# A change to a kernel

A Trainium2 kernel in raw Bass. Each change is traced through the code before it is run; then its result is given, and at the end why.

## The inputs

The reference program's inputs, by name, type and shape:

~~~text
x: float32 [50000, 96]
src: int32 [50000]
dst: int32 [50000]
edge_attr_32: float32 [50000, 32]
L0_gnn_W: float32 [96, 96]
L0_gnn_b: float32 [96]
L1_gnn_W1_msg: float32 [96, 96]
L1_gnn_W1_edge: float32 [32, 96]
L1_gnn_W1_root: float32 [96, 96]
L1_gnn_b1: float32 [96]
L1_gnn_W2_msg: float32 [96, 96]
L1_gnn_W2_edge: float32 [32, 96]
L1_gnn_W2_root: float32 [96, 96]
L1_gnn_b2: float32 [96]
L2_gnn_W: float32 [96, 96]
L2_gnn_b: float32 [96]
L3_gnn_W: float32 [96, 96]
L3_gnn_att_src: float32 [96]
L3_gnn_att_dst: float32 [96]
L3_gnn_bias: float32 [96]
~~~

## The kernel

This version passes the check below. Parts that the changes do not touch are left out, as marked.

~~~python
import numpy as np
import concourse.bass as bass
from concourse import mybir
from contextlib import ExitStack
F32 = mybir.dt.float32
I32 = mybir.dt.int32
F16 = mybir.dt.float16
ALU = mybir.AluOpType
ACT = mybir.ActivationFunctionType
D = 96
DE = 32
Q = 8
# ... lines 13 to 31 left out
LEAK = 0.01
# ... lines 33 to 55 left out
def width(c):
    return STARTS[c + 1] - STARTS[c]
def span(c):
    return slice(STARTS[c], STARTS[c + 1])
def part_of(table, c):
    if c < NL:
        return table[0:EP, :].rearrange("(p k) d -> p k d", p=128)[:, span(c), :]
    return table[EP:TR, :].rearrange("(p k) d -> p k d", k=1)
def sums_of(hist, c):
    return hist.rearrange("(p k) d -> p k d", p=128)[:, span(c), :]
# ... lines 66 to 98 left out
def clear(sp, sems):
# ... lines 100 to 102 left out
    for first, last in zip(firsts, lasts):
        sp.sem_clear(range(first, last + 1))
def turn(pe, psum, tile_of, n, ident):
    for q in range(n):
        last = pe.transpose(psum[0:D, q * 128:(q + 1) * 128], tile_of(q), ident[:, :])
    return last
# ... lines 109 to 120 left out
def norm_stats(dve, tile_of, n, st, mv, u, done):
# ... lines 122 to 124 left out
    for q in range(n):
        last = dve.bn_aggr(mv[:, u, q, :], st[:, q, :])
    last.then_inc(done, 1)
# ... lines 128 to 130 left out
def norm_apply(act, tile_of, out_of, rstd, shift, u, n):
    for q in range(n):
        last = act.activation(out_of(q), tile_of(q), ACT.Identity, bias=shift[:, u, q:q + 1],
                              scale=rstd[:, u, q:q + 1])
    return last
def segment_kernel(nc, x, src_k, dst_ext, dst_before, starts, edge_k, W0, b0, W1m, W1e, W1r, b1, W2m, W2e, W2r, b2,
                   Wg, bg, Wa, att, ba, out):
    ctx = ExitStack()
    with ctx:
# ... lines 140 to 156 left out
        k.before = sb("before", [128, 128])
# ... lines 158 to 168 left out
        k.lastok = sb("lastok", [128, K])
# ... lines 170 to 173 left out
        k.through = sb("through", [D, 128])
# ... lines 175 to 182 left out
        k.O = sb("O", [128, K + 1, D])
# ... lines 184 to 194 left out
def numbering(nc, k, stage, src_k, dst_ext, x, xraw):
    EXACT = 3
    ctx = ExitStack()
    with ctx:
# ... lines 199 to 206 left out
        last = sb("last", [128, K])
# ... lines 208 to 301 left out
        def _(dve):
# ... lines 303 to 308 left out
            dve.tensor_scalar(last[:, :], k.next_same[:, :], -1.0, 1.0, ALU.mult, ALU.add)
            dve.drain()
            dve.tensor_tensor_scan(upto[:, :], last[:, :], last[:, :], 0.0, ALU.add, ALU.max)\
               .then_inc(totals, 1)
            dve.drain()
            dve.tensor_tensor(lasts[:, :], upto[:, :], last[:, :], ALU.subtract)
            dve.tensor_copy(lasti[:, :], last[:, :])
# ... lines 316 to 324 left out
            dve.scalar_tensor_tensor(hi[:, :], hi[:, :], 1.0, last[:, :], ALU.add, ALU.mult)
# ... lines 326 to 410 left out
def entry(nc, k, stage, x, dst_before, starts, xs):
# ... lines 412 to 420 left out
    with ctx:
# ... lines 422 to 440 left out
        after = sb("after", [128, 128])
# ... lines 442 to 451 left out
        spare = k.O[:, HELD_BACK * Q:LATE * Q, :].rearrange("p a b -> p (a b)")
        turned_hi = k.O[:, LATE * Q:K, :].rearrange("p a b -> p (a b)")[:, 0:TILES * 64].bitcast(F16)
        halves = lambda at, n: spare[:, at // 2:(at + n) // 2].bitcast(F16)
        width = 2 * HOT * KP
# ... lines 456 to 462 left out
        psS, psA, psB, psI, psC, psT = ps("psS"), ps("psA"), ps("psB"), ps("psI"), ps("psC"), ps("psT")
# ... lines 464 to 514 left out
        def _(pool):
# ... lines 516 to 519 left out
            for c in range(LATE):
# ... lines 521 to 525 left out
                for q in range(tiles(c)):
                    at = cols(c).start + q
                    pool.indirect_dma_start(k.O[:, at, :], None, x,
# ... lines 529 to 531 left out
        def _(dve):
# ... lines 533 to 559 left out
            dve.tensor_tensor(k.lastok[:, :], t[:, 0:K], k.dead[:, :], ALU.subtract)
# ... lines 561 to 663 left out
        def _(act):
            act.wait_ge(keyed, 1)
            for c in range(NHOT + 1):
# ... lines 667 to 677 left out
                if c < GROUPS:
                    act.wait_ge(src_turned, c + 1)
                    act.activation(turned_hi[:, c * HOT * 128:(c + 1) * HOT * 128], psT[:, :], ACT.Copy)\
# ... lines 681 to 693 left out
        def _(pe):
            for c in range(NHOT + 1):
                u, n = c % 2, hots(c)
                first, final = c == 0, c == NHOT
                if c < NHOT:
                    pe.wait_ge(s_hot, c + 1)
                    if c < GROUPS:
# ... lines 701 to 704 left out
                        for q in range(n):
                            turned = pe.matmul(psT[:, q * 128:(q + 1) * 128], hot_s_hi[:, u, q, :], ident_16[:, :],
# ... lines 707 to 732 left out
def layer0(nc, k, stage, old, x, xraw, xs, hist, t1, r1, W0, b0, Wm, Wr, b):
# ... lines 734 to 736 left out
    with ctx:
# ... lines 738 to 748 left out
        F = sb("F", [128, 1, YW])
        inv = sb("inv", [128, 4, Q])
# ... lines 751 to 758 left out
        N = psN[:, :].rearrange("p (q d) -> p q d", q=Q)
        P = psP[:, :].rearrange("p (b d) -> p b d", b=4)
# ... lines 761 to 823 left out
        def _(pool):
            for c in range(LATE, NCH + 1):
                for q in range(tiles(c)):
                    at = cols(c).start + q
                    pool.indirect_dma_start(k.O[:, at, :], None, x,
# ... lines 829 to 847 left out
        def _(dve):
# ... lines 849 to 851 left out
            def chain(c):
                S = tile(c)
                if c < RAW:
                    dve.wait_ge(raw_in[c % SLOTS], 16 * (c // SLOTS + 1))
                    dve.memset(S[:, :, COUNT:YW], 1.0)
                    dve.tensor_tensor(S[:, :, 0:D], S[:, :, 0:D],
                                      k.raw_factor[:, span(c)].unsqueeze(2).to_broadcast([128, Q, D]), ALU.mult)
                else:
                    dve.wait_ge(gathered.of(c), gathered.by(c))
                    dve.tensor_copy(k.src[:, span(c)], S[:, :, ROW])
# ... lines 862 to 876 left out
            def join(c):
                u, n, v = c % 2, width(c), inv[:, c % 4, 0:width(c)]
                block = STARTS[c] // Q if c < NL else NCH
                if c == NL or STARTS[c] % Q == 0:
# ... lines 881 to 885 left out
                    for q in range(0, tiles(block), 2):
                        a, n2 = cols(block).start + q, min(2, tiles(block) - q)
                        dve.tensor_tensor(k.O[:, a:a + n2, :], k.O[:, a:a + n2, :],
# ... lines 889 to 892 left out
                if c < NL:
                    dve.tensor_tensor(v, v, k.lastok[:, span(c)], ALU.mult)
                    dve.drain()
                dve.wait_ge(mixed, c + 1)
                for q in range(n):
                    at = STARTS[c] + q
                    last = dve.scalar_tensor_tensor(k.O[:, at, :], N[:, q, 0:D], inv[:, c % 4, q:q + 1],
                                                    k.O[:, at, :], ALU.mult, ALU.add)
                last.then_inc(joined, 1)
                dve.drain()
                norm_stats(dve, lambda q: k.O[:, STARTS[c] + q, :], n, st, mv, u, measured)
# ... lines 904 to 925 left out
        def _(act):
            def count(c):
# ... lines 928 to 930 left out
                act.activation(inv[:, c % 4, 0:width(c)], tile(c)[:, :, COUNT], ACT.Sqrt).then_inc(counted, 1)
# ... lines 932 to 935 left out
            def apply(c):
                act.wait_ge(factored, c + 1)
                own = lambda q: k.O[:, STARTS[c] + q, :]
# ... lines 939 to 946 left out
            def take(c):
# ... lines 948 to 951 left out
                if width(c) > 1:
                    to = tr_out[:, u, :, :].rearrange("p (b q) d -> p b (q d)", b=4)
                    for a in range(0, width(c) // 2, 2):
                        z = min(a + 2, width(c) // 2)
                        last = act.activation(to[:, a:z, :], P[:, a:z, 0:4 * D], ACT.Copy)
                    last.then_inc(taken, 1)
# ... lines 958 to 974 left out
        def _(pe):
# ... lines 976 to 985 left out
            def turn_x(c, i):
                pe.wait_ge(normed, c + 1)
                turn_half(c, i, psX, lambda q: k.O[:, STARTS[c] + q, :], copied_x, turned_x)
            def mix(c):
# ... lines 990 to 992 left out
                for q in range(width(c)):
                    last = pe.matmul(N[:, q, 0:D], sT[:, c % 2, q * 128:(q + 1) * 128], w0[:, :], start=True, stop=True)
                last.then_inc(mixed, 1)
            def multiply(c):
# ... lines 997 to 999 left out
                for q in range(width(c)):
                    last = pe.matmul(P[:, q // 2, q % 2 * 2 * D:(q % 2 + 1) * 2 * D],
                                     xT[:, c % 2, q * 128:(q + 1) * 128], w[:, :], start=True, stop=True)
                last.then_inc(multiplied, 1)
# ... lines 1004 to 1017 left out
def layer1(nc, k, stage, old, name, table, root_rows, hist, edge_k, We, to, node):
# ... lines 1019 to 1023 left out
    with ctx:
# ... lines 1025 to 1032 left out
        F = sb("F", [128, 1, D])
        R = sb("R", [128, HELD, Q, D])
# ... lines 1035 to 1037 left out
        if first:
# ... lines 1039 to 1042 left out
            psT, psP = ps("psT", 2), ps("psP", 4)
            P = psP[:, :].rearrange("p (q d) -> p q d", q=Q)
# ... lines 1045 to 1147 left out
        def _(dve):
# ... lines 1149 to 1187 left out
            def join(c):
# ... lines 1189 to 1192 left out
                if c < NL:
                    for q in range(n):
                        at = STARTS[c] + q
                        last = dve.scalar_tensor_tensor(R[:, s, q, :], tile(c)[:, q, :], k.lastok[:, at:at + 1],
                                                        R[:, s, q, :], ALU.mult, ALU.add)
                else:
                    last = dve.tensor_tensor(r, F[:, :, :], r, ALU.add)
                dve.drain()
                if first:
                    for q in range(n):
                        last = dve.scalar_tensor_tensor(r[:, q, :], r[:, q, :], LEAK, r[:, q, :], ALU.mult, ALU.max)
                    last.then_inc(joined, 1)
                else:
                    dve.scalar_tensor_tensor(leaked[:, 0:n, :], r, LEAK, r, ALU.mult, ALU.max).then_inc(joined, 1)
                    dve.drain()
                    dve.tensor_tensor(k.O[:, span(c), :], k.O[:, span(c), :], leaked[:, 0:n, :], ALU.add)
                    dve.drain()
                    norm_stats(dve, lambda q: k.O[:, STARTS[c] + q, :], n, st, mv, c % 2, measured)
# ... lines 1211 to 1238 left out
        def _(act):
# ... lines 1240 to 1242 left out
            def copy(c):
# ... lines 1244 to 1246 left out
                act.activation(xT[0:D, 0:width(c) * 128], psT[0:D, 0:width(c) * 128], ACT.Copy).then_inc(copied, 1)
# ... lines 1248 to 1260 left out
            def apply(c):
                u, n = c % 2, width(c)
                act.wait_ge(factored, c + 1)
                own = lambda q: k.O[:, STARTS[c] + q, :]
# ... lines 1265 to 1268 left out
                act.activation(m[:, 0:n, :], k.O[:, span(c), :], ACT.Relu).then_inc(relued, 1)
# ... lines 1270 to 1281 left out
                    apply(t - 1)
        @block.tensor
        def _(pe):
            pe.wait_ge(weights, 16 * PACK + 48 if first else 16 * PACK)
            pe.wait_ge(ready, 1)
            def edges(c):
                if first:
                    if 1 <= c < NCH:
                        pe.wait_ge(added, c)
                else:
                    if WAYS <= c < NCH:
                        pe.wait_ge(chained, c - WAYS + 1)
                    pe.wait_ge(gathered.of(c), gathered.by(c))
                for a in range(0, width(c), 4):
                    n, at = min(4, width(c) - a), STARTS[c] % Q + a
                    if not first:
                        pe.matmul(V(c)[:, a:a + n, :], k.ident[:, :], tile(c)[:, a:a + n, :], start=True, stop=False,
                                  skip_group_check=True)
                    pe.wait_ge(edge_in[at // 4], 16 * (STARTS[c] // Q + 1))
                    mine = we[:, at % PACK * D:(at % PACK + n) * D].rearrange("p (q d) -> p q d", q=n)
                    pe.matmul(V(c)[:, a:a + n, :], edge[:, at // PACK, :], mine,
                              start=first, stop=True, skip_group_check=not first).then_inc(edged, 1)
            def close():
                pe.wait_ge(chained, NL)
                pe.transpose(psE[0][0:D, 0:128], tile(NL - 1)[:, width(NL - 1) - 1, :], k.ident[:, :]).then_inc(ends_turned, 1)
                pe.wait_ge(ends_chained, 1)
                pe.transpose(psE[0][:, 512:512 + D], chain_out[:, 0:128], k.ident[0:D, 0:D]).then_inc(carried, 1)
            def turn_rows(c):
                pe.wait_ge(joined, c + 1)
                if c >= 1:
                    pe.wait_ge(copied, c)
                turn(pe, psT, lambda q: R[:, c % HELD, q, :], width(c), k.ident).then_inc(turned, 1)
            def multiply(c):
                pe.wait_ge(copied, c + 1)
                if c >= 1:
                    pe.wait_ge(taken_r, c)
                for q in range(width(c)):
                    last = pe.matmul(P[:, q, 0:2 * D], xT[:, q * 128:(q + 1) * 128], w[:, :], start=True, stop=True)
                last.then_inc(multiplied, 1)
            edges(0)
            for t in range(LAST + 1):
                if first and t >= 1:
                    multiply(t - 1)
                for c in entering(t + 1):
                    edges(c)
                if t == NL:
                    close()
                if first and t < NL + 1:
                    turn_rows(t)
def layer2(nc, k, stage, old, table, hist, t4, Wg, bg, Wa, att, ba):
    SLOTS = 3
    W2 = 2 * D
    ctx = ExitStack()
    with ctx:
        def sb(name, shape, dt=F32):
            return ctx.enter_context(nc.sbuf_tensor("l2_" + name, shape, dt))
        def ps(name, banks):
            return ctx.enter_context(nc.psum_tensor("l2_" + name, [128, banks * 512], F32))
        def sem(name):
            return stage.sem("l2_" + name)
        wg = sb("wg", [D + 1, D])
        w4 = sb("w4", [D + 1, D + 2])
        waT = sb("waT", [D, D])
        att_in = sb("att_in", [D, 2])
        G = sb("G", [128, SLOTS, Q, W2])
        F = sb("F", [128, 1, W2])
        inv = sb("inv", [128, 2, Q, D])
        vT = sb("vT", [D + 1, Q * 128])
        xT = sb("xT", [D + 1, Q * 128])
        st = sb("st", [128, Q, 6])
        mv = sb("mv", [128, 2, Q, 2])
        lg = sb("lg", [128, 2, Q])
        rstd = sb("rstd", [128, 2, Q])
        shift = sb("shift", [128, 2, Q])
        t_out = sb("t_out", [128, 2, Q, D + 2])
        carry = sb("carry", [128, W2])
        psT, psX, psN, psP = ps("psT", 2), ps("psX", 2), ps("psN", 2), ps("psP", 2)
        N = psN[:, :].rearrange("p (q d) -> p q d", q=Q)
        W4 = D + 2
        PACK = 5
# ... lines 1362 to 1367 stand in the diff
        ready = sem("ready")
        set_up = sem("set_up")
        widened = sem("widened")
        gathered = Landed(k, "l2", SLOTS)
        kept = [sem(f"kept{s}") for s in range(SLOTS)]
        headed = k.sem("l2_headed")
        chained = sem("chained")
        linked = sem("linked")
        carried = sem("carried")
        copied = sem("copied")
        inverted = sem("inverted")
        joined = sem("joined")
        turned_v = sem("turned_v")
        copied_v = sem("copied_v")
        mixed = sem("mixed")
        added = sem("added")
        measured = sem("measured")
        rooted = sem("rooted")
        factored = sem("factored")
        normed = sem("normed")
        turned_x = sem("turned_x")
        copied_x = sem("copied_x")
        multiplied = sem("multiplied")
        taken = sem("taken")
        taken_own = sem("taken_own")
        stored = [sem(f"stored{u}") for u in range(2)]
        tile = lambda c: place(G, c) if c < NL else F[:, :, :]
        LATE = 0
        LAST = NL + LATE + 5
        block = ctx.enter_context(nc.Block())
        @block.sync
        def _(sp):
            clear(sp, old.sems)
            sp.dma_start(wg[0:D, :], Wg).then_inc(weights, 16)
            sp.dma_start(wg[D:D + 1, :], bg).then_inc(weights, 16)
            sp.dma_start(w4[0:D, 0:D], Wa).then_inc(weights, 16)
            sp.dma_start(att_in[:, :], att).then_inc(weights, 16)
            sp.wait_ge(ready, 1)
            sp.dma_start(w4[D:D + 1, 0:D], ba).then_inc(weights, 16)
            for t in range(LAST + 1):
                if t < NCH - 1:
                    sp.wait_ge(chained, t + 1)
                    sp.dma_start(sums_of(hist, t), tile(t)).then_inc(kept[t % SLOTS], 16)
                for c in due(t - 4, LATE):
                    u, n = c % 2, width(c)
                    sp.wait_ge(taken, c + 1)
                    sp.dma_start(part_of(t4, c), t_out[:, u, 0:n, :]).then_inc(stored[u], 16)
            for u in range(2):
                sp.wait_ge(stored[u], 16 * rounds(NL + 1, u, 2))
        @block.gpsimd
        def _(pool):
            for c in range(NL):
                s = c % SLOTS
                if SLOTS <= c < NCH:
                    pool.wait_ge(joined, c - SLOTS + 1)
                    pool.wait_ge(chained, c - SLOTS + 2)
                    pool.wait_ge(kept[s], 16 * (c // SLOTS))
                for q in range(width(c)):
                    at = STARTS[c] + q
                    pool.indirect_dma_start(tile(c)[:, q, :], None, table,
                                            bass.IndirectOffsetOnAxis(k.src[:, at:at + 1], 0))\
                        .then_inc(gathered.of(c), 16)
            for s in range(SLOTS):
                pool.wait_ge(kept[s], 16 * kept_before(s, SLOTS))
            pool.indirect_dma_start(F[:, 0, :], None, hist, bass.IndirectOffsetOnAxis(k.hrow[:, 0:1], 0))\
                .then_inc(headed, 16)
        @block.vector
        def _(dve):
            dve.memset(w4[D:D + 1, :], 0.0).then_inc(ready, 1)
            dve.memset(vT[D:D + 1, :], 1.0)
            dve.memset(xT[D:D + 1, :], 1.0).then_inc(ready, 1)
            dve.wait_ge(set_up, 1)
            dve.tensor_copy(waT[:, :], psT[0:D, 0:D]).then_inc(widened, 1)
            dve.wait_ge(set_up, 2)
            dve.tensor_copy(w4[0:D, D:D + 2], psX[0:D, 0:2]).then_inc(widened, 1)
            def chain(c):
                S = tile(c)
                dve.wait_ge(gathered.of(c), gathered.by(c))
                dve.drain()
                for q in range(width(c)):
                    at = STARTS[c] + q
                    if at:
                        if q and at > 1:
                            dve.wait_ge(linked, links(c, q - 1))
                        before = S[:, q - 1, :] if q else tile(c - 1)[:, width(c - 1) - 1, :]
                        done = dve.scalar_tensor_tensor(S[:, q, :], before, k.cont[:, at:at + 1], S[:, q, :],
                                                        ALU.mult, ALU.add)
                        done.then_inc(linked if q < width(c) - 1 else chained, 1)
            def close():
                dve.wait_ge(carried, 1)
                dve.tensor_copy(carry[:, :], sums).then_inc(copied, 1)
                dve.wait_ge(headed, 16)
# ... lines 1460 to 1479 stand in the diff
                dve.wait_ge(mixed, c + 1)
                dve.tensor_tensor(k.O[:, span(c), :], k.O[:, span(c), :], N[:, 0:n, 0:D], ALU.add).then_inc(added, 1)
            def measure(c):
                u, n = c % 2, width(c)
                dve.drain()
                norm_stats(dve, lambda q: k.O[:, STARTS[c] + q, :], n, st, mv, u, measured)
            def factors(c):
                dve.wait_ge(rooted, c + 1)
                norm_shift(dve, mv, rstd, shift, c % 2, width(c), factored)
            def take_own(c):
                dve.wait_ge(taken, c + 1)
                dve.tensor_copy(k.own[:, span(c), :], t_out[:, c % 2, 0:width(c), D:D + 2]).then_inc(taken_own, 1)
            for t in range(LAST + 1):
                for c in due(t - 1, LATE):
                    divide(c)
                for c in due(t - 3, LATE):
                    factors(c)
                for c in due(t - 1, LATE):
                    join(c)
                for c in due(t - 5, LATE):
                    take_own(c)
                for c in due(t - 2, LATE):
                    add(c)
                if t == NCH + 1:
                    close()
                for c in entering(t):
                    chain(c)
                for c in due(t - 2, LATE):
                    measure(c)
# ... lines 1509 to 1519 stand in the diff
            def copy_v(c):
                act.wait_ge(turned_v, c + 1)
                if c >= 1:
                    act.wait_ge(mixed, c)
                act.activation(vT[0:D, 0:width(c) * 128], psT[0:D, 0:width(c) * 128], ACT.Copy).then_inc(copied_v, 1)
            def root(c):
                u, n = c % 2, width(c)
                act.wait_ge(measured, c + 1)
                act.activation(lg[:, u, 0:n], mv[:, u, 0:n, 1], ACT.Ln, bias=k.eps[:, :])
                act.drain()
                act.activation(rstd[:, u, 0:n], lg[:, u, 0:n], ACT.Exp, scale=-0.5).then_inc(rooted, 1)
            def apply(c):
                act.wait_ge(factored, c + 1)
                own = lambda q: k.O[:, STARTS[c] + q, :]
                norm_apply(act, own, own, rstd, shift, c % 2, width(c)).then_inc(normed, 1)
            def copy_x(c):
                act.wait_ge(turned_x, c + 1)
                if c >= 1:
                    act.wait_ge(multiplied, c)
                act.activation(xT[0:D, 0:width(c) * 128], psX[0:D, 0:width(c) * 128], ACT.Copy).then_inc(copied_x, 1)
            def take(c):
                u, n = c % 2, width(c)
                act.wait_ge(multiplied, c + 1)
                if c >= 2:
                    act.wait_ge(stored[u], 16 * (c // 2))
                    act.wait_ge(taken_own, c - 1)
                for a, z, P in parts(n):
                    last = act.activation(t_out[:, u, a:z, :], P[:, 0:z - a, :], ACT.Copy)
                last.then_inc(taken, 1)
            act.preload_act_table_set("natural_log_exp_and_others")
            act.wait_ge(ready, 2)
            for t in range(LAST + 1):
                for c in due(t - 3, LATE):
                    apply(c)
                for c in due(t - 4, LATE):
                    take(c)
                for c in due(t - 1, LATE):
                    copy_v(c)
                for c in due(t - 3, LATE):
                    copy_x(c)
                for c in due(t, LATE):
                    invert(c)
                for c in due(t - 2, LATE):
                    root(c)
        @block.tensor
        def _(pe):
            pe.wait_ge(weights, 80)
            pe.wait_ge(ready, 2)
            pe.transpose(psT[0:D, 0:D], w4[0:D, 0:D], k.ident[0:D, 0:D]).then_inc(set_up, 1)
            pe.wait_ge(widened, 1)
            pe.matmul(psX[0:D, 0:2], waT[:, :], att_in[:, :], start=True, stop=True).then_inc(set_up, 1)
            pe.wait_ge(widened, 2)
            def turn_v(c):
                pe.wait_ge(joined, c + 1)
                if c >= 1:
                    pe.wait_ge(copied_v, c)
                turn(pe, psT, lambda q: inv[:, c % 2, q, :], width(c), k.ident).then_inc(turned_v, 1)
            def mix(c):
                pe.wait_ge(copied_v, c + 1)
                if c >= 1:
                    pe.wait_ge(added, c)
                for q in range(width(c)):
                    last = pe.matmul(N[:, q, 0:D], vT[:, q * 128:(q + 1) * 128], wg[:, :], start=True, stop=True)
                last.then_inc(mixed, 1)
            def turn_x(c):
                pe.wait_ge(normed, c + 1)
                if c >= 1:
                    pe.wait_ge(copied_x, c)
                turn(pe, psX, lambda q: k.O[:, STARTS[c] + q, :], width(c), k.ident).then_inc(turned_x, 1)
            def multiply(c):
                pe.wait_ge(copied_x, c + 1)
                if c >= 1:
                    pe.wait_ge(taken, c)
                for a, z, P in parts(width(c)):
                    for q in range(a, z):
                        last = pe.matmul(P[:, q - a, :], xT[:, q * 128:(q + 1) * 128], w4[:, :],
                                         start=True, stop=True)
                last.then_inc(multiplied, 1)
            for t in range(LAST + 1):
                for c in due(t - 4, LATE):
# ... lines 1600 to 1610 left out
def layer3(nc, k, stage, t4, hist, out):
# ... lines 1612 to 1615 left out
    with ctx:
# ... lines 1617 to 1623 left out
        F = sb("F", [128, 1, YW])
# ... lines 1625 to 1651 left out
        psB = ctx.enter_context(nc.psum_tensor("l3_psB", [128, 1024], F32))
# ... lines 1653 to 1695 left out
        def _(pool):
# ... lines 1697 to 1712 left out
            def scatter(c):
                u = c % 2
                pool.wait_ge(normed, c + 1)
                for q in range(width(c)):
                    at = STARTS[c] + q
                    pool.indirect_dma_start(out, bass.IndirectOffsetOnAxis(k.nidx[:, at:at + 1], 0),
                                            k.O[:, at, :], None, bounds_check=NP - 1,
# ... lines 1720 to 1730 left out
        def _(dve):
# ... lines 1732 to 1735 left out
            dve.tensor_tensor(to_score[:, :], k.own[:, 0:K, 1], k.lastok[:, :], ALU.mult)
            dve.tensor_scalar(not_last[:, :], k.lastok[:, :], -1.0, BIG, ALU.add, ALU.mult)
# ... lines 1738 to 1747 left out
            def score(c):
# ... lines 1749 to 1754 left out
                dve.tensor_tensor(e[:, 0:n], S[:, :, SCORE], to_score[:, span(c)], ALU.add)
# ... lines 1756 to 1758 left out
                dve.tensor_tensor_scan(now, k.restart[:, span(c)], e[:, 0:n], top[:, at:at + 1], ALU.add, ALU.max)
# ... lines 1760 to 1762 left out
                dve.tensor_tensor(dd[:, u, 2, 0:n], now, not_last[:, span(c)], ALU.add)
# ... lines 1764 to 1766 left out
                dve.tensor_tensor(dd[:, u, 0, 0:n], dd[:, u, 0, 0:n], k.restart[:, span(c)], ALU.add)
                compare(c)
            def compare(c):
                u, n = c % 2, width(c)
                dve.tensor_tensor(mx[:, u, 0:n], dd[:, u, 2, 0:n], own_score[:, span(c)], ALU.max)
                dve.drain()
                dve.tensor_tensor(dd[:, u, 2, 0:n], dd[:, u, 2, 0:n], mx[:, u, 0:n], ALU.subtract)
                dve.tensor_tensor(dd[:, u, 3, 0:n], own_score[:, span(c)], mx[:, u, 0:n], ALU.subtract)\
# ... lines 1775 to 1844 left out
            def measure(c):
                u, n = c % 2, width(c)
                dve.wait_ge(tanhed, c + 1)
                dve.tensor_tensor(e_out[:, c % 3, 0:n, :], tanhs[:, 0:n, :], k.O[:, span(c), :], ALU.add)\
# ... lines 1849 to 1872 left out
        def _(act):
# ... lines 1874 to 1897 left out
            def apply(c):
                u, n = c % 2, width(c)
                act.wait_ge(factored, c + 1)
                norm_apply(act, lambda q: e_out[:, c % 3, q, :], lambda q: k.O[:, STARTS[c] + q, :], rstd, shift, u, n)\
# ... lines 1902 to 1956 left out
~~~

## The check

Each version is built for the chip and then run in the instruction-level simulator with its race detector on. The run must end, and the outputs must be finite and agree with the reference within bounds. A version can fail by a data race, a semaphore race, a deadlock, NaN or inf, wrong values, a read of memory that it has not written, or a refusal by the build. The simulator fills memory that was never written with NaN and refuses most reads of bytes that still belong to an earlier tile. The race detector takes semaphore waits and drains, with what follows from them, as order. Queue order serves between TensorE's matmuls and transposes, except in the row-tile case below; on another engine it does not order a compute instruction's write after an earlier compute instruction's read, whatever the distance. It also counts as data races, when nothing orders them, two engines on one PSUM bank and 32-partition quadrant, reads included; two matmuls from different row tiles of one tiling mode into one bank and quadrant; and two Pool instructions in which different Q7 cores both read or both write the same 16 partitions, the cores being counted from each operand's start partition. A wait on an engine's compute instruction covers its earlier compute instructions. Most reads of SBUF or PSUM bytes last written under another tensor's name are refused, padding included.

## Change 1, to the kernel above

~~~diff
--- before.py
+++ after.py
@@ -1362,6 +1362,7 @@
         P0 = psP[:, 0:PACK * W4].rearrange("p (q d) -> p q d", q=PACK)
         P1 = psP[:, 512:512 + (Q - PACK) * W4].rearrange("p (q d) -> p q d", q=Q - PACK)
         sums = psT[:, 512:512 + W2]
+        shares = psT[:, :].rearrange("p (q d) -> p q d", q=Q)[:, :, 0:D]
         def parts(n):
             return [(0, min(n, PACK), P0)] + ([(PACK, n, P1)] if n > PACK else [])
         weights = sem("weights")
@@ -1460,20 +1461,19 @@
                 select_head(dve, k, F, tile, W2)
                 dve.tensor_tensor(F[:, 0, :], F[:, 0, :], carry[:, :], ALU.add).then_inc(chained, 1)
             def divide(c):
-                v = inv[:, c % 2, 0:width(c), :]
+                v = shares[:, 0:width(c), :]
                 dve.wait_ge(inverted, c + 1)
                 dve.tensor_tensor(v, v, tile(c)[:, :, D:W2], ALU.mult)
             def join(c):
                 u, n = c % 2, width(c)
-                v = inv[:, u, 0:n, :]
                 dve.drain()
                 if c < NL:
                     for q in range(n):
                         at = STARTS[c] + q
-                        last = dve.scalar_tensor_tensor(inv[:, u, q, :], inv[:, u, q, :], k.lastok[:, at:at + 1],
+                        last = dve.scalar_tensor_tensor(inv[:, u, q, :], shares[:, q, :], k.lastok[:, at:at + 1],
                                                         k.O[:, at, :], ALU.mult, ALU.add)
                 else:
-                    last = dve.tensor_tensor(v, v, k.O[:, span(c), :], ALU.add)
+                    last = dve.tensor_tensor(inv[:, u, 0:n, :], shares[:, 0:n, :], k.O[:, span(c), :], ALU.add)
                 last.then_inc(joined, 1)
             def add(c):
                 n = width(c)
@@ -1509,11 +1509,10 @@
         @block.scalar
         def _(act):
             def invert(c):
-                u, n = c % 2, width(c)
-                v = inv[:, u, 0:n, :]
+                v = shares[:, 0:width(c), :]
                 act.wait_ge(chained, c + 1)
-                if c >= 2:
-                    act.wait_ge(turned_v, c - 1)
+                if c >= 1:
+                    act.wait_ge(copied_v, c)
                 act.activation(v, tile(c)[:, :, 0:D], ACT.Ln)
                 act.drain()
                 act.activation(v, v, ACT.Exp, scale=-1.0).then_inc(inverted, 1)
~~~

### Trace

1. The diff, hunk by hunk.
   - It adds `shares = psT[:, :].rearrange("p (q d) -> p q d", q=Q)[:, :, 0:D]`. This views the two banks of `psT` as eight 128-word slots and uses the first 96 words of each. Slots 0 to 3 are bank 0 and slots 4 to 7 are bank 1.
   - `divide` multiplies in `shares` instead of in `inv[:, c % 2]`.
   - `join` reads `shares` and writes `inv[:, u]`, for both c < NL and c == NL.
   - `invert` writes `shares`. Its guard `if c >= 2: act.wait_ge(turned_v, c - 1)` becomes `if c >= 1: act.wait_ge(copied_v, c)`.

2. Shapes and bytes. `psT` is `ps("psT", 2)`, 1024 fp32 words, and 8 × 128 = 1024. The slice gives [128, 8, 96]. For width 8, `tile(c)[:, :, 0:D]` is [128, 8, 96] and `v` matches. For c = NL, F gives [128, 1, 96] against `shares[:, 0:1, :]`. No memory is allocated.

3. Operand legality.
   - `invert` is ScalarE from SBUF to PSUM, then PSUM to PSUM, all fp32. The Trainium skill's PSUM page allows 4-byte writes from ScalarE and VectorE.
   - `divide` takes `shares` from PSUM and `tile(c)[:, :, D:W2]` from SBUF.
   - `join` takes `shares` from PSUM and `k.O` from SBUF, with the scalar `k.lastok` in SBUF.
   - The same page says a second PSUM tensor input of a VectorE instruction reads as zeros. Each of these has exactly one, so that hazard is absent. Every operand starts at partition 0, and no GpSimd or DMA operand touches PSUM.

4. First trip, c = 0: could ACT write `psT` while the set-up still uses it? PE transposes into `psT[0:D, 0:D]`, and DVE reads it in `dve.tensor_copy(waT[:, :], psT[0:D, 0:D])` after `set_up` 1. `invert(0)` waits `chained` 1, which the later DVE work of `chain(0)` raises. That wait covers the earlier copy, and the copy had waited for the transpose. `invert(0)` therefore follows both.

5. A middle trip, c = 5, psT in order.
   - `invert(5)` waits `copied_v` 5, which `copy_v(4)` raises. That instruction is the last reader of `psT` for chunk 4, and it waited `turned_v` 5, so PE's writes for chunk 4 are finished too.
   - Ln, `act.drain()`, Exp, then `inverted` 6.
   - `divide(5)` waits `inverted` 6. `join(5)` drains before it reads the product.
   - `joined` becomes 6 at the last instruction of `join(5)`, covering all its reads.
   - `turn_v(5)` waits `joined` 6 and `copied_v` 5, then overwrites `psT`.
   - `copy_v(5)` waits `turned_v` 6.
   ACT, DVE, PE and ACT again take the banks strictly in turn. The new wait is what keeps `invert(c)` off the banks until chunk c - 1 has been copied out.

6. Did the removed wait protect `inv`? `turned_v` c - 1 kept slot c % 2 until `turn_v(c - 2)` had read it. Now the first writer of the slot is `join(c)`. For c = 5 it follows `inverted` 6, hence `copied_v` 5, hence `turned_v` 5, which means `turn_v(4)` is done. `turn_v(3)` precedes that, so slot 1 is free. Each `inv[:, u, q, :]` with q < n is written by `join` before PE reads it.

7. Could the earlier wait in `invert` stop ACT against itself? In iteration t ACT runs `copy_v` over `due(t - 1, LATE)` and later `invert` over `due(t, LATE)`. With one chunk per call, `copy_v(t - 1)` has been issued before `invert(t)` and nothing circular arises.
   - `copy_v(t - 1)` needs `turned_v` t, so `join(t - 1)`, so `invert(t - 1)`, from the previous iteration.
   - In DVE's iteration t, `factors(t - 3)` before that join needs `root(t - 3)`, also from ACT's iteration t - 1.
   - `chain(t)` comes after `add(t - 2)`, which needs `copy_v(t - 2)`, again from iteration t - 1.
   Two chunks in one `due` call would make `invert(c + 1)` wait for a copy issued only in the next iteration. The body of `due` is left out. `LAST = NL + LATE + 5` together with `due(t - 5, LATE)` places c = NL exactly at the last trip when LATE = 0, which fits one chunk per step.

8. The other tenant of `psT`: `sums = psT[:, 512:512 + W2]`, in bank 1. PE writes it for the carry in left-out lines, and DVE reads it in `close()` after `carried`. Can it meet `shares`? A collision needs a chunk wider than 4 in flight at that time.
   - `entry` and `layer0` walk blocks up to NCH, and `block = STARTS[c] // Q if c < NL else NCH` maps chunks to blocks of 8.
   - The slot guard `if SLOTS <= c < NCH` and the stores for `t < NCH - 1` leave chunks NCH - 1, NCH and NCH + 1 as parts of the last block.
   - NL is then NCH + 2, and `close()` comes at t = NCH + 1, which is NL - 1. `layer1` indexes `edge_in[at // 4]` with `STARTS[c] % Q + a`, which fits halves of 4.
   The split itself is in an unseen line.

9. The last trips with those widths.
   - Chunks NL - 3, NL - 2 and NL - 1 have widths 4, 2 and 1, so their `shares` and transposes use bank 0 only.
   - The last wide chunk is NL - 4. PE's carry needs the chained ends through chunk NL - 1, from DVE's iteration NCH - 1. TensorE runs `mix(NL - 4)` in its iteration NL - 2, before the carry, and that waits `copied_v` NL - 3. The wide chunk has left bank 1 by then.
   - `invert(NL - 2)` may run beside the carry, but in bank 0 against bank 1. The PSUM page says different banks run clean.
   - `invert(NL)` waits `chained` NL + 1, raised in `close()` after `sums` was copied to `carry`. Its width 1 is also bank 0.
   PE's own wait before the carry is unseen.

10. Written state and values. Ln writes every word that Exp, `divide` and `join` read. `turn_v` then replaces the slots by transposes that accumulate nothing. The 32 words at the end of each slot are not read through `shares`. Columns 0:128 on partitions 0:96 are rewritten by `turn_v` before `copy_v` reads them. The arithmetic is unchanged: exp(-ln(sum)) times the weighted sum, times `lastok`, plus `k.O`; the NL form omits `lastok` as before.

11. Weighing. No printed line shows a fault. The riskiest new access is ACT's Ln write into `psT` over chunk c - 1's transposes. It is closed by `act.wait_ge(copied_v, c)`, whose increment follows `turned_v`. What remains open is a bank 1 race with `sums` if the tail chunks were wider than 4, and a stall if `due` gave two chunks in one step; the printed structure speaks against both. The forecast is that the version passes.

Verdict before the run: it passes the check (chance of passing: 80 in 100).

### Result

The version passed the check. It also gave the right result on a Trainium2 chip.

## Why change 1 passed

A near version failed with a data race:

~~~text
RaceCondition: Single-core race (core 0)
WRITE(l2_psT) without proper synchronization with prior op READ(l2_psT) which is Activation instruction #2356, but this WRITE is only synchronized with Activation instructions through #2355.
Prior Instruction I-30695 : ACT Activation wait:S[l2_turned_v]>=1 out=[dt.float32@l2_vT_set:[[1024, 96], [1, 1024]]] in=[dt.float32@l2_psT_set:[[1024, 96], [1, 1024]], 0, 1, 0] func=ActivationFunctionType.Copy  update:S[l2_copied_v]++1
Current Instruction I-30697 : ACT Activation wait:S[l2_chained]>=2 out=[dt.float32@l2_psT_set:[[1024, 128], [128, 8], [1, 96]]] in=[dt.float32@l2_G_set+1536:[[4608, 128], [192, 8], [1, 96]], 0, 1, 0] func=ActivationFunctionType.Ln 
~~~

From that version to this one:

~~~diff
--- before.py
+++ after.py
@@ -1512,4 +1512,6 @@
                 v = shares[:, 0:width(c), :]
                 act.wait_ge(chained, c + 1)
+                if c >= 1:
+                    act.wait_ge(copied_v, c)
                 act.activation(v, tile(c)[:, :, 0:D], ACT.Ln)
                 act.drain()
~~~

The change makes ScalarE a writer of `psT`. Before it, `invert` wrote `inv`, and only TensorE wrote the banks that `copy_v` reads, with `turn_v` waiting `copied_v`. Now `invert(c)` writes `shares` over the transposes of chunk c - 1, which `copy_v(c - 1)` reads on the same engine.

The line that holds is `act.wait_ge(copied_v, c)` under `if c >= 1`. The near version lacks just those two lines. Its message names the pair: I-30695, the Copy waiting `l2_turned_v` >= 1, is `copy_v(0)`. I-30697, the Ln waiting `l2_chained` >= 2, is `invert(1)`. The `chained` wait orders the Ln only after Activation instructions through #2355, and the Copy is #2356. With the wait, `copied_v` 1 is met only when that Copy has completed.

The deciding rule comes from the check and the message: on ScalarE, queue order does not order a write after an earlier read. The Trainium skill's PSUM page calls ScalarE's queue strict FIFO, but does not say that this makes such an overwrite safe. The near version on a chip: not run.

The same wait replaces the old `turned_v` guard of `inv`: `copied_v` c implies that `turn_v(c - 1)`, and so `turn_v(c - 2)`, is done.

The trace in hindsight. Step 5 decided it: `copied_v` 5 comes from `copy_v(4)`, the last reader of `psT` for chunk 4. Its counts recompute, as do those of steps 6 and 7. Step 7 rested on the left-out body of `due`; steps 8 and 9 inferred NL = NCH + 2 and tail widths of at most 4, and did not see TensorE's wait before the carry. The run shows no hang and no reported race between `shares` and `sums`, which settles those doubts for the simulator; the inferred widths themselves are not shown. The right result on the chip is a separate observation.

To carry over. When a change makes ScalarE write a PSUM buffer that an earlier ScalarE instruction reads, look for a wait from which that reader's completion follows, or an explicit drain; here `chained` did not cover the Copy and `copied_v` did.
